# A change to a kernel

A Trainium2 kernel in raw Bass. Each change is traced through the code before it is run; then its result is given, and at the end why.

## The inputs

From the reference program:

~~~python
kernel_name = 'mk_macaron_d1_jaxref_r8_12f43a'
~~~

The reference program's inputs, by name, type and shape:

~~~text
L0_attn_x: float32 [8, 1024, 128]
L0_attn_w_q: float32 [128, 128]
L0_attn_w_k: float32 [128, 128]
L0_attn_w_v: float32 [128, 128]
L0_ffn_input_ids: int32 [2, 64]
L0_ffn_gate_w: float32 [16, 128]
L0_ffn_gate_b: float32 [16]
L0_ffn_w13: float32 [16, 128, 128]
L0_ffn_w2: float32 [16, 128, 64]
L0_ffn_w13_s: float32 [128, 128]
L0_ffn_w2_s: float32 [128, 64]
~~~

## The kernel

This version passes the check below. Parts that the changes do not touch are left out, as marked.

~~~python
from contextlib import ExitStack
import numpy as np
import concourse.bass as bass
from concourse import mybir
P = 128
B, M, D = 8, 1024, 128
INTER, NEXP, TOPK = 64, 16, 4
ROUTE_SCALE = 2.5
EPS = 1e-5
TILE = 512
NB = TILE // P
TILES = B * M // TILE
PAIRS = NEXP * INTER // P
UNITS = PAIRS + 1
QB = M // P
SCORE_SCALE = float(1.0 / np.sqrt(np.float32(D)))
MASKED = -3.0e38
SENTINEL, TAKEN = -3.0e38, 3.0e38
TINY = 1.0e-30
ROUTE = 15
PT_CHUNKS = 12
F32 = mybir.dt.float32
F32R = mybir.dt.float32r
ALU = mybir.AluOpType
ACT = mybir.ActivationFunctionType
AX_X = mybir.AxisListType.X
G_BANK, U_BANK, YT_BANK, Y_BANK, T_BANK = (0, 1), (2, 3), 4, (5, 6), 7
PT_BANK, O_BANK, M_BANK = 4, 6, (5, 7)
STEP_ITEMS = [[("xnT", 0), ("xnT", 1)], [("qkv", 0), ("qkv", 1), ("qkv", 2)], [("qkv", 3), ("qkv", 4), ("qkT", 0)],
              [("qkv", 5), ("qkT", 1)], [("qkv", 6), ("probT", 4), ("qkv", 7)], [("qkT", 2), ("probT", 5)],
              [("qkT", 3), ("probT", 6)], [("probT", 7)]]
SLOTS = [item for step in STEP_ITEMS for item in step]
ITEMS = [item for item in SLOTS if item[0] != "probT"]
def step_items(step):
    items = STEP_ITEMS[step]
    at = items.index(("probT", step)) if step >= NB else 1
    return items[:at], [item for item in items[at:] if item[0] != "probT"]
ROPE_BUFS = 4
LAG = 3
EARLY = 2
COMB_LOADS = 4
def macaron(nc, x, w13T, w2T, wqkvT, gwT, gate_b, ident_d, mask_d, cos_d, sin_d, comb_d, out):
    x_v = x.rearrange("b (n p) d -> p (b n) d", p=P)
    out_v = out.rearrange("b (n p) d -> p (b n) d", p=P)
    with ExitStack() as ctx:
        def sb(name, shape, dt=F32):
            return ctx.enter_context(nc.sbuf_tensor(name, shape, dt))
        def sem(name):
            return ctx.enter_context(nc.semaphore(name))
        bank = ctx.enter_context(nc.psum_tensor("bank", [P, 8, 512], F32))
        X = sb("X", [P, (B + 1) * QB, D])
        ident = sb("ident", [P, P])
        w13_h = sb("w13_h", [P, UNITS * 2 - 1, P], F32R)
        w13_l = sb("w13_l", [P, UNITS * 2 - 1, P], F32R)
# ... lines 55 to 58 left out
        gw_f = sb("gw_f", [P, NEXP])
        gw_hl = sb("gw_hl", [P, 2 * NEXP], F32R)
# ... lines 61 to 118 left out
        w13_f, w2_f = parts["w13"], parts["w2"]
        wqkv_f, mask_f = (parts[n].rearrange("p n c -> p (n c)") for n in ("wqkv", "mask"))
        x_loaded = [sem(f"x_loaded{n}") for n in range(3)]
# ... lines 122 to 125 left out
        consts_set = sem("consts_set")
        gw_hi = sem("gw_hi")
        w13_hi = [sem(f"w13_hi{n}") for n in range(2)]
# ... lines 129 to 131 left out
        gw_split = sem("gw_split")
        w13_split = [sem(f"w13_split{n}") for n in range(2)]
# ... lines 134 to 168 left out
        a_xn_done = sem("a_xn_done")
# ... lines 170 to 179 left out
        qkT_l_done = sem("qkT_l_done")
# ... lines 181 to 187 left out
        attn_done = sem("attn_done")
        early = slice(0, 2 * EARLY), slice(2 * EARLY, 2 * UNITS - 1)
        def wait(eng, s, n):
            if not isinstance(n, int) or n > 0:
                eng.wait_ge(s, n)
        def tile_blocks(T):
            return bass.ds(NB * T, NB)
        def ln_count(T):
            return T + 1 + ln_count.phase
        def ffn_phase(base):
            ln_count.phase = base // TILES
        block = ctx.enter_context(nc.Block())
        @block.sync
        def _(sp):
            def load(dst, src, s):
                sp.dma_start(dst, src).then_inc(s, 16)
# ... lines 204 to 223 left out
            def store(t):
                sp.wait_ge(x_done, TILES + 1 + t)
                sp.dma_start(out_v[:, tile_blocks(t), :], X[:, tile_blocks(t), :]).then_inc(stored, 16)
            def ffn(base, stores):
                comb_rows(base, 0)
                if stores:
                    sp.wait_ge(scores_ready, B * QB)
                else:
                    load(wqkv_f, wqkvT, attn_loaded)
                    load(mask_f, mask_d, attn_loaded)
                    load(cos[:], cos_d, attn_loaded)
                    load(sin[:], sin_d, attn_loaded)
                comb_rows(base + 1, 1)
                with sp.Fori(0, TILES // 2 - 1) as k:
                    for q in range(2):
                        comb_rows(base + 2 * k + 2 + q, q)
                        if stores:
                            store(2 * k + q)
                if stores:
                    store(TILES - 2)
                    store(TILES - 1)
            ffn(0, False)
            sp.wait_ge(scores_ready, (B - 1) * QB)
            ffn(TILES, True)
            sp.wait_ge(stored, 16 * TILES)
        @block.gpsimd
        def _(pool):
            nc.gpsimd.memset(neg_half[:], -0.5).then_inc(consts_set, 1)
            nc.gpsimd.memset(neg_one[:], -1.0).then_inc(consts_set, 1)
            nc.gpsimd.memset(take[:], SENTINEL).then_inc(consts_set, 1)
            nc.gpsimd.memset(biased[:], SENTINEL).then_inc(consts_set, 1)
            nc.gpsimd.memset(X[:, B * QB:, :], 0.0).then_inc(consts_set, 1)
            pool.wait_ge(consts_set, 2)
            def low_half(lo, f, hi, done):
                nc.gpsimd.tensor_tensor(lo, f, hi.bitcast(F32), ALU.subtract).then_inc(done, 1)
            def ffn_rstd(T):
# ... lines 260 to 266 left out
            def ffn_tile(T, q, last):
                for j in range(UNITS):
                    g, k = (q + j) % 2, j % 3
                    if j == 0:
                        wait(pool, h_lo_done, UNITS * T)
                    elif j == PAIRS:
                        pool.wait_ge(h_lo_done, UNITS * T + j)
                    pool.wait_ge(h_hi_done, UNITS * T + j + 1)
                    if j < PAIRS:
                        low_half(h_l[k][:], h[g], h_h[k][:], h_lo_done)
                    else:
                        low_half(h_h[k][INTER:P, :], h[g][0:INTER, :], h_h[k][0:INTER, :], h_lo_done)
                    if j == 2 and not last:
                        ffn_rstd(T + 2)
            def ffn(base):
                ffn_phase(base)
                ffn_rstd(base)
                ffn_rstd(base + 1)
                if base == 0:
                    pool.wait_ge(w13_hi[1], 1)
                    low_half(w13_l[:, early[1], :], w13_f[:, early[1], :], w13_h[:, early[1], :], w13_split[1])
                    pool.wait_ge(w2_hi, 1)
                    low_half(w2_l[:], w2_f, w2_h[:], w2_split)
                ffn_tile(base, 0, False)
                if base == 0:
                    pool.wait_ge(h_lo_done, UNITS)
                    pool.wait_ge(wqkv_hi, 1)
                    low_half(wqkv_l[:], wqkv_f, wqkv_h[:], wqkv_split)
                with pool.Fori(0, TILES // 2 - 1) as k:
                    ffn_tile(base + 2 * k + 1, 1, False)
                    ffn_tile(base + 2 * k + 2, 0, False)
                ffn_tile(base + TILES - 1, 1, True)
                pool.wait_ge(h_lo_done, UNITS * (base + TILES))
            def attn_rstd(b):
                pool.wait_ge(a_var_done, b + 1)
                nc.gpsimd.tensor_tensor(rstd[:], var_eps[:], neg_half[:], ALU.pow).then_inc(a_rstd_done, 1)
# ... lines 303 to 313 left out
            def attn_prep(b, p):
                for n in range(QB):
                    rope(b, p, n)
                attn_rstd(b + 1)
# ... lines 318 to 327 left out
        def _(act):
            def copy(dst, src):
                return nc.scalar.activation(dst, src, ACT.Copy)
            def ffn_xn(T, Tx, n):
                if n == 0:
                    act.wait_ge(neg_shift_done, ln_count(T))
                    wait(act, xnT_ready, T)
                ins = nc.scalar.activation(xn[:, n, :], X[:, bass.ds(NB * Tx + n, 1), :].rearrange("p a d -> p (a d)"),
                                           ACT.Identity, bias=neg_shift[:, n:n + 1], scale=rstd[:, n:n + 1])
                if n == NB - 1:
                    ins.then_inc(xn_done, 1)
            def ffn_xh(T, q):
                act.wait_ge(xnT_ready, T + 1)
                copy(xh[q][:], bank[:, T_BANK, :]).then_inc(xh_done, 1)
            def ffn_gsilu(T):
                act.wait_ge(route_step, ROUTE * T + 4)
                nc.scalar.activation(gsilu[:], logit[:], ACT.Silu).then_inc(gsilu_done, 1)
            def ffn_combT(T, q):
                act.wait_ge(combT_ready, T + 1)
                wait(act, comb_written, 16 * (T - 1))
                copy(combT[q][:], bank[0:NEXP, T_BANK, :]).then_inc(combT_done, 1)
# ... lines 349 to 364 left out
            def ffn_yT(T, q):
                act.wait_ge(down_done, UNITS * (T + 1))
                wait(act, y_ready, T)
                copy(yT, bank[:, Y_BANK[q], :]).then_inc(yT_done, 1)
            def ffn_tile(T, Tx, q, first, last):
                for j in range(UNITS):
                    if j == 0 and not last:
                        ffn_xh(T + 1, 1 - q)
                    if j == 6 and not last:
                        ffn_combT(T + 1, 1 - q)
                    ffn_silu(T, q, j)
                    if j >= 1:
                        ffn_h_hi(T, q, j - 1)
                    elif not first:
                        ffn_h_hi(T - 1, 1 - q, UNITS - 1)
                    if j == 2 and not last:
                        ffn_gsilu(T + 1)
                    if j == LAG and not first:
                        ffn_yT(T - 1, 1 - q)
                    if j >= UNITS - 1 - NB and j < UNITS - 1 and not last:
                        ffn_xn(T + 2, Tx + 2, j - (UNITS - 1 - NB))
            def ffn(base):
                ffn_phase(base)
                start = base == 0
                if start:
                    act.wait_ge(gate_loaded, 16 * 3)
                    copy(gw_hl[:, 0:NEXP], gw_f[:]).then_inc(gw_hi, 1)
                    act.wait_ge(w13_loaded[0], 16)
                    copy(w13_h[:, early[0], :], w13_f[:, early[0], :]).then_inc(w13_hi[0], 1)
                for n in range(NB):
                    ffn_xn(base, 0, n)
                ffn_xh(base, 0)
                if start:
                    act.wait_ge(w13_loaded[1], 16)
                    copy(w13_h[:, early[1], :], w13_f[:, early[1], :]).then_inc(w13_hi[1], 1)
                ffn_gsilu(base)
                for n in range(NB):
                    ffn_xn(base + 1, 1, n)
                if start:
                    act.wait_ge(w2_loaded, 16)
                    copy(w2_h[:], w2_f).then_inc(w2_hi, 1)
                ffn_combT(base, 0)
                ffn_tile(base, 0, 0, True, False)
                if start:
                    act.wait_ge(attn_loaded, 16 * 4)
                    copy(wqkv_h[:], wqkv_f).then_inc(wqkv_hi, 1)
                    copy(mask[:], mask_f).then_inc(consts_rounded, 1)
                    copy(ident_r[:], ident[:]).then_inc(consts_rounded, 1)
                with act.Fori(0, TILES // 2 - 1) as k:
                    ffn_tile(base + 2 * k + 1, 2 * k + 1, 1, False, False)
                    ffn_tile(base + 2 * k + 2, 2 * k + 2, 0, False, False)
                T = base + TILES - 1
                ffn_tile(T, TILES - 1, 1, False, True)
                ffn_h_hi(T, 1, UNITS - 1)
                ffn_yT(T, 1)
            def attn_item(item, b, p):
                kind, n = item
                m = M_BANK[SLOTS.index(item) % 2]
                if kind == "xnT":
                    act.wait_ge(a_xnT_ready, 2 * b + n + 1)
                    copy(xh[n][:], bank[:, m, :]).then_inc(a_xh_done, 1)
                elif kind == "qkv":
                    act.wait_ge(qkv_ready, QB * b + n + 1)
                    copy(qkv[p][:, n, :], bank[:, m, 0:3 * D]).then_inc(qkv_done, 1)
                else:
                    act.wait_ge(qkT_ready, QB // 2 * b + n + 1)
                    copy(qkT_h[p][:, :, 2 * P * n:2 * P * (n + 1)],
                         bank[:, m, :].rearrange("p (w c) -> p w c", w=2)).then_inc(qkT_h_done, 1)
            def attn_exp(b, p, i):
                s, w = i % 2, (i + 1) * P
                act.wait_ge(negmax_done, QB * b + i + 1)
                if i >= 2:
                    act.wait_ge(probT_ready, PT_CHUNKS * b + chunk_index(i - 2, 1) + 1)
                else:
                    wait(act, probT_ready, PT_CHUNKS * (b - 1) + chunk_index(QB - 2 + i, 1) + 1)
                nc.scalar.activation(prob[s][:, 0:w],
                                     bank[:, 2 * s:2 * s + 2, :].rearrange("p a c -> p (a c)")[:, 0:w],
                                     ACT.Exp, bias=negmax[s][:],
                                     accum_out=rowsum[p][:, i:i + 1]).then_inc(exp_done, 1)
            def attn_probT(b, i, c, last):
                s, m = i % 2, chunk_index(i, c)
                blocks = min(4, i + 1 - 4 * c)
                act.wait_ge(probT_ready, PT_CHUNKS * b + m + 1)
                if c == 0 and i >= 2:
                    act.wait_ge(pv_ready, QB * b + i - 1)
                elif c == 0:
                    wait(act, pv_ready, QB * (b - 1) + QB - 1 + i)
                copy(probT[s][:, 4 * c:4 * c + blocks, :].rearrange("p a c -> p (a c)"),
                     bank[:, probT_bank(i, c, last), 0:blocks * P]).then_inc(probT_done, 1)
            def attn_batch(b, p, last):
                for i in range(QB):
                    before, after = ([], []) if last else step_items(i)
                    attn_probT(b, i, 0, last)
                    for item in before:
                        attn_item(item, b + 1, 1 - p)
                    if i >= NB:
                        attn_probT(b, i, 1, last)
                    if i + 1 < QB:
                        attn_exp(b, p, i + 1)
                    elif not last:
                        attn_exp(b + 1, 1 - p, 0)
                    for item in after:
                        attn_item(item, b + 1, 1 - p)
            ffn(0)
            for item in ITEMS:
                attn_item(item, 0, 0)
            attn_exp(0, 0, 0)
            attn_batch(0, 0, False)
            with act.Fori(0, B // 2 - 1) as k:
                attn_batch(2 * k + 1, 1, False)
                attn_batch(2 * k + 2, 0, False)
            attn_batch(B - 1, 1, True)
            ffn(TILES)
        @block.vector
        def _(dve):
            def low_half(lo, f, hi, done):
                nc.vector.tensor_tensor(lo, f, hi.bitcast(F32), ALU.subtract).then_inc(done, 1)
            def ln_stats(blocks, first_block, done, at=0):
                for n in range(blocks):
                    ins = nc.vector.bn_stats(stats[:, at + n, :], X[:, bass.ds(first_block + n, 1), :].rearrange("p a d -> p (a d)"))
                ins.then_inc(done, 1)
# ... lines 486 to 491 left out
            def ln_apply(blocks, first_block, done, at=0):
                for n in range(at, at + blocks):
                    ins = nc.vector.tensor_scalar(xn[:, n, :], X[:, bass.ds(first_block + n - at, 1), :].rearrange("p a d -> p (a d)"),
                                                  mv[:, n, 0:1], rstd[:, n:n + 1], ALU.subtract, ALU.mult)
                ins.then_inc(done, 1)
            def ffn_xl(T, q):
                dve.wait_ge(xh_done, T + 1)
                nc.vector.tensor_tensor(xl[q][:], bank[:, T_BANK, :], xh[q][:].bitcast(F32),
                                        ALU.subtract).then_inc(xl_done, 1)
            def ffn_logit0(T):
                dve.wait_ge(logits_ready, T + 1)
                nc.vector.reduce_sum(logit0[:], bank[:, T_BANK, 0:NB * 2 * NEXP].rearrange("p (n a e) -> p n e a", n=NB, a=2),
                                     AX_X).then_inc(route_step, 1)
            def ffn_clamp(T):
                dve.wait_ge(route_step, ROUTE * T + 1)
                nc.vector.tensor_scalar(near0[:], logit0[:], -TINY, TINY, ALU.max, ALU.min).then_inc(route_step, 1)
            def ffn_near0(T):
                dve.wait_ge(route_step, ROUTE * T + 2)
                nc.vector.tensor_tensor(near0[:], near0[:], logit0[:], ALU.is_equal).then_inc(route_step, 1)
            def ffn_logit(T):
                dve.wait_ge(route_step, ROUTE * T + 3)
                nc.vector.scalar_tensor_tensor(logit[:], near0[:], 2 * TINY, logit0[:], ALU.mult, ALU.add).then_inc(route_step, 1)
            def ffn_recip(T):
                dve.wait_ge(route_step, ROUTE * T + 4)
                nc.vector.reciprocal(rlogit[:], logit[:]).then_inc(route_step, 1)
            def ffn_score(T):
                dve.wait_ge(gsilu_done, T + 1)
                dve.wait_ge(route_step, ROUTE * T + 5)
                nc.vector.tensor_tensor(score[:], gsilu[:], rlogit[:], ALU.mult).then_inc(route_step, 1)
            def ffn_bias(T):
                dve.wait_ge(route_step, ROUTE * T + 6)
                nc.vector.tensor_tensor(biased[:, :, 0:NEXP], score[:],
                                        gb[:].rearrange("p (a e) -> p a e", a=1).to_broadcast([P, NB, NEXP]),
                                        ALU.add).then_inc(route_step, 1)
            def ffn_biased(T):
                dve.wait_ge(route_step, ROUTE * T + 7)
            def ffn_max(T):
                for n in range(NB):
                    ins = nc.vector.max(top8[:, n, :], biased[:, n, 0:NEXP])
                ins.then_inc(route_step, 1)
            def ffn_top(T):
                dve.wait_ge(route_step, ROUTE * T + 8)
                nc.vector.tensor_copy(take[:, :, 0:TOPK], top8[:, :, 0:TOPK]).then_inc(route_step, 1)
            def ffn_take(T):
                dve.wait_ge(route_step, ROUTE * T + 9)
            def ffn_mark(T):
                for n in range(NB):
                    ins = nc.vector.match_replace(marked[:, n, :], take[:, n, :], biased[:, n, :], TAKEN)
                ins.then_inc(route_step, 1)
            def ffn_chosen(T):
                dve.wait_ge(route_step, ROUTE * T + 10)
                nc.vector.tensor_tensor(chosen[:], marked[:, :, 0:NEXP], biased[:, :, 0:NEXP],
                                        ALU.not_equal).then_inc(route_step, 1)
            def ffn_wsel(T):
                dve.wait_ge(route_step, ROUTE * T + 11)
                nc.vector.tensor_tensor(wsel[:], score[:], chosen[:], ALU.mult).then_inc(route_step, 1)
            def ffn_wsum(T):
                dve.wait_ge(route_step, ROUTE * T + 12)
                nc.vector.reduce_sum(wsum[:], wsel[:], AX_X).then_inc(route_step, 1)
            def ffn_rsum(T):
                dve.wait_ge(route_step, ROUTE * T + 13)
                nc.vector.reciprocal(rsum[:], wsum[:]).then_inc(route_step, 1)
            def ffn_comb(T):
                dve.wait_ge(route_step, ROUTE * T + 14)
                wait(dve, combT_ready, T)
                nc.vector.scalar_tensor_tensor(comb[:], wsel[:], ROUTE_SCALE,
                                               rsum[:].rearrange("p (n e) -> p n e", e=1).to_broadcast([P, NB, NEXP]),
                                               ALU.mult, ALU.mult).then_inc(route_step, 1)
# ... lines 560 to 563 left out
            def ffn_h(T, q, j):
                g = (q + j) % 2
                wait(dve, h_lo_done, UNITS * T + j - 1)
                if j < PAIRS:
                    dve.wait_ge(weighted_done, PAIRS * T + j + 1)
                    dve.wait_ge(up_ready, PAIRS * T + j + 1)
                    nc.vector.tensor_tensor(h[g], weighted[j % 2], bank[:, U_BANK[j % 2], :], ALU.mult).then_inc(h_done, 1)
                else:
                    dve.wait_ge(silu_done, UNITS * T + j + 1)
                    nc.vector.tensor_tensor(h[g][0:INTER, :], silu[g][0:INTER, :], bank[INTER:P, G_BANK[g], :],
                                            ALU.mult).then_inc(h_done, 1)
            def ffn_stats(T, Tx, n):
                ins = nc.vector.bn_stats(stats[:, n, :], X[:, bass.ds(NB * Tx + n, 1), :].rearrange("p a d -> p (a d)"))
                if n == NB - 1:
                    ins.then_inc(stats_done, 1)
            def ffn_stats_wait(T):
                dve.wait_ge(stats_done, ln_count(T))
            def ffn_mv(T):
                for n in range(NB):
                    ins = nc.vector.bn_aggr(mv[:, n, :], stats[:, n, :])
                ins.then_inc(mv_done, 1)
            def ffn_var(T):
                dve.wait_ge(mv_done, ln_count(T))
                nc.vector.tensor_scalar_add(var_eps[:, 0:NB], mv[:, 0:NB, 1], EPS).then_inc(var_done, 1)
            def residual(T, Tx):
                dve.wait_ge(y_ready, T + 1)
                xt = X[:, tile_blocks(Tx), :]
                nc.vector.scalar_tensor_tensor(xt, bank[:, YT_BANK, :].rearrange("p (n d) -> p n d", n=NB), 0.5, xt,
                                               ALU.mult, ALU.add).then_inc(x_done, 1)
            def ffn_tile(T, Tx, q, first, last):
                N, L, Lx = T + 1, T + 2, Tx + 2
                if last:
                    for j in range(PAIRS):
                        ffn_weighted(T, q, j)
                        if j == 7 and not first:
                            residual(T - 1, Tx - 1)
                        ffn_h(T, q, j)
                    ffn_h(T, q, PAIRS)
                    return
                ffn_xl(N, 1 - q)
                ffn_weighted(T, q, 0)
                ffn_stats(L, Lx, 0)
                ffn_h(T, q, 0)
                ffn_stats(L, Lx, 1)
                ffn_logit0(N)
                ffn_weighted(T, q, 1)
                ffn_clamp(N)
                ffn_h(T, q, 1)
                ffn_near0(N)
                ffn_stats(L, Lx, 2)
                ffn_stats(L, Lx, 3)
                ffn_logit(N)
                ffn_stats_wait(L)
                ffn_weighted(T, q, 2)
                ffn_mv(L)
                ffn_recip(N)
                ffn_h(T, q, 2)
                ffn_score(N)
                ffn_var(L)
                ffn_bias(N)
                ffn_biased(N)
                ffn_weighted(T, q, 3)
                ffn_max(N)
                ffn_h(T, q, 3)
                ffn_top(N)
                ffn_take(N)
                ffn_weighted(T, q, 4)
                ffn_mark(N)
                ffn_h(T, q, 4)
                ffn_chosen(N)
                ffn_wsel(N)
                ffn_wsum(N)
                ffn_rsum(N)
                ffn_comb(N)
                for j in (5, 6):
                    ffn_weighted(T, q, j)
                    ffn_h(T, q, j)
                ffn_weighted(T, q, 7)
                if not first:
                    residual(T - 1, Tx - 1)
                ffn_h(T, q, 7)
                ffn_h(T, q, 8)
            def ffn(base):
                ffn_phase(base)
                start = base == 0
                if start:
                    dve.wait_ge(x_loaded[0], 16)
                for n in range(NB):
                    ffn_stats(base, 0, n)
                ffn_stats_wait(base)
                ffn_mv(base)
                ffn_var(base)
                if start:
                    dve.wait_ge(gw_hi, 1)
                    low_half(gw_hl[:, NEXP:2 * NEXP], gw_f[:], gw_hl[:, 0:NEXP], gw_split)
                    dve.wait_ge(w13_hi[0], 1)
                    low_half(w13_l[:, early[0], :], w13_f[:, early[0], :], w13_h[:, early[0], :], w13_split[0])
                ffn_xl(base, 0)
                if start:
                    dve.wait_ge(x_loaded[1], 16)
                for n in range(NB):
                    ffn_stats(base + 1, 1, n)
                ffn_logit0(base)
                ffn_clamp(base)
                ffn_stats_wait(base + 1)
                ffn_near0(base)
                ffn_mv(base + 1)
                ffn_logit(base)
                ffn_var(base + 1)
                ffn_recip(base)
                if start:
                    dve.wait_ge(consts_set, 5)
                ffn_score(base)
                ffn_bias(base)
                ffn_biased(base)
                ffn_max(base)
                ffn_top(base)
                ffn_take(base)
                ffn_mark(base)
                ffn_chosen(base)
                ffn_wsel(base)
                ffn_wsum(base)
                ffn_rsum(base)
                ffn_comb(base)
                ffn_tile(base, 0, 0, True, False)
                if start:
                    dve.wait_ge(x_loaded[2], 16)
                with dve.Fori(0, TILES // 2 - 1) as k:
                    ffn_tile(base + 2 * k + 1, 2 * k + 1, 1, False, False)
                    ffn_tile(base + 2 * k + 2, 2 * k + 2, 0, False, False)
                ffn_tile(base + TILES - 1, TILES - 1, 1, False, True)
                residual(base + TILES - 1, TILES - 1)
            def attn_item(item, b, p):
                kind, n = item
                m = M_BANK[SLOTS.index(item) % 2]
                if kind == "xnT":
                    dve.wait_ge(a_xh_done, 2 * b + n + 1)
                    nc.vector.tensor_tensor(xl[n][:], bank[:, m, :], xh[n][:].bitcast(F32),
                                            ALU.subtract).then_inc(a_xl_done, 1)
                elif kind == "qkv":
                    s = n % ROPE_BUFS
                    dve.wait_ge(qkv_done, QB * b + n + 1)
                    wait(dve, rot_done, QB * b + n - ROPE_BUFS + 1)
                    nc.vector.tensor_tensor(rope_c[s][:], qkv[p][:, n, 0:2 * D].rearrange("p (w d) -> p w d", w=2),
                                            cos[:, n, :, :], ALU.mult).then_inc(rope_c_done, 1)
                else:
                    dve.wait_ge(qkT_h_done, QB // 2 * b + n + 1)
                    cols = slice(2 * P * n, 2 * P * (n + 1))
                    nc.vector.tensor_tensor(qkT_l[p][:, :, cols], bank[:, m, :].rearrange("p (w c) -> p w c", w=2),
                                            qkT_h[p][:, :, cols].bitcast(F32), ALU.subtract).then_inc(qkT_l_done, 1)
            def attn_max(b, i):
                s, w = i % 2, (i + 1) * P
                wait(dve, exp_done, QB * b + i - 1)
                dve.wait_ge(scores_ready, QB * b + i + 1)
                nc.vector.reduce_max(negmax[s][:], bank[:, 2 * s:2 * s + 2, :].rearrange("p a c -> p (a c)")[:, 0:w],
                                     AX_X, negate=True).then_inc(negmax_done, 1)
            def attn_rrow(b, p, i):
                dve.wait_ge(exp_done, QB * b + i + 1)
                nc.vector.reciprocal(rrow[p][:, i:i + 1], rowsum[p][:, i:i + 1]).then_inc(rrow_done, 1)
            def attn_residual(b, p, i):
                dve.wait_ge(rrow_done, QB * b + i + 1)
                dve.wait_ge(pv_ready, QB * b + i + 1)
                xb = X[:, bass.ds(QB * b + i, 1), :].rearrange("p a d -> p (a d)")
                nc.vector.scalar_tensor_tensor(xb, bank[:, O_BANK, 0:D], rrow[p][:, i:i + 1], xb,
                                               ALU.mult, ALU.add).then_inc(attn_done, 1)
            def attn_stats(b):
                dve.wait_ge(a_stats_done, 2 * b + 2)
            def attn_ln(b, part):
                if part < 2:
                    ln_stats(NB, QB * b + NB * part, a_stats_done, NB * part)
                elif part == 2:
                    ln_mean_var(QB, b + 1, a_mv_done, a_var_done)
                else:
                    half = part - 3
                    dve.wait_ge(a_rstd_done, b + 1)
                    wait(dve, a_xnT_ready, 2 * (b - 1) + half + 1)
                    ln_apply(NB, QB * b + NB * half, a_xn_done, NB * half)
            def attn_batch(b, p, first, last):
                for i in range(QB):
                    if i >= 1:
                        attn_residual(b, p, i - 1)
                    elif not first:
                        attn_residual(b - 1, 1 - p, QB - 1)
                    if i == 5 and not last:
                        attn_stats(b + 2)
                    if i + 1 < QB:
                        attn_max(b, i + 1)
                    elif not last:
                        attn_max(b + 1, 0)
                    attn_rrow(b, p, i)
                    if not last:
                        for item in sum(step_items(i), []):
                            attn_item(item, b + 1, 1 - p)
                        if i >= 3:
                            attn_ln(b + 2, i - 3)
            ffn(0)
            dve.wait_ge(attn_loaded, 16 * 4)
            dve.wait_ge(x_done, TILES)
            def attn_row_ln(b):
                for part in range(5):
                    if part == 2:
                        attn_stats(b)
                    attn_ln(b, part)
            attn_row_ln(0)
            for item in ITEMS:
                attn_item(item, 0, 0)
            attn_row_ln(1)
            attn_max(0, 0)
            attn_batch(0, 0, True, False)
            with dve.Fori(0, B // 2 - 1) as k:
                attn_batch(2 * k + 1, 1, False, False)
                attn_batch(2 * k + 2, 0, False, False)
            attn_batch(B - 1, 1, False, True)
            attn_residual(B - 1, 1, QB - 1)
            dve.wait_ge(attn_done, B * QB)
            ffn(TILES)
        @block.tensor
        def _(pe):
            def mm(dst, lhsT, rhs, start, stop):
                return nc.tensor.matmul(dst, lhsT, rhs, start=start, stop=stop)
            def mm3(dst, lh, ll, rh, rl, start=True, stop=True):
                mm(dst, lh, rh, start, False)
                mm(dst, lh, rl, False, False)
                return mm(dst, ll, rh, False, stop)
            def ffn_xnT(T):
                pe.wait_ge(xn_done, ln_count(T))
                wait(pe, combT_done, T)
                for n in range(NB):
                    ins = nc.tensor.transpose(bank[:, T_BANK, n * P:(n + 1) * P], xn[:, n, :], ident[:])
                ins.then_inc(xnT_ready, 1)
            def ffn_logits(T, q):
                pe.wait_ge(xl_done, T + 1)
                for n in range(NB):
                    blk, at = slice(n * P, (n + 1) * P), 2 * NEXP * n
                    mm(bank[:, T_BANK, at:at + 2 * NEXP], xh[q][:, blk], gw_hl[:], True, False)
                    ins = mm(bank[:, T_BANK, at:at + NEXP], xl[q][:, blk], gw_hl[:, 0:NEXP], False, True)
                ins.then_inc(logits_ready, 1)
            def ffn_combT(T):
                pe.wait_ge(route_step, ROUTE * (T + 1))
                for n in range(NB):
                    ins = nc.tensor.transpose(bank[0:NEXP, T_BANK, n * P:(n + 1) * P], comb[:, n, :], ident[:])
                ins.then_inc(combT_ready, 1)
            def ffn_y(T):
                pe.wait_ge(yT_done, T + 1)
                wait(pe, x_done, T)
                for n in range(NB):
                    ins = nc.tensor.transpose(bank[:, YT_BANK, n * P:(n + 1) * P], yT[:, n * P:(n + 1) * P], ident[:])
                ins.then_inc(y_ready, 1)
            def ffn_up(T, q, j):
                g, c = (q + j) % 2, j % 2
                if j == 1:
                    wait(pe, h_done, UNITS * T)
                else:
                    wait(pe, silu_done, UNITS * T + j - 1)
                mm3(bank[:, G_BANK[g], :], w13_h[:, 2 * j, :], w13_l[:, 2 * j, :], xh[q][:], xl[q][:]).then_inc(gate_ready, 1)
                if j < PAIRS:
                    if j >= 2:
                        pe.wait_ge(h_done, UNITS * T + j - 1)
                    else:
                        wait(pe, h_done, UNITS * (T - 1) + PAIRS - 1 + j)
                    mm3(bank[:, U_BANK[c], :], w13_h[:, 2 * j + 1, :], w13_l[:, 2 * j + 1, :],
                        xh[q][:], xl[q][:]).then_inc(up_ready, 1)
            def ffn_down(T, q, j):
                pe.wait_ge(h_lo_done, UNITS * T + j + 1)
                if j == 0:
                    wait(pe, yT_done, T - 1)
                Y, k = bank[:, Y_BANK[q], :], j % 3
                if j < PAIRS:
                    mm(Y, w2_h[:, j, :], h_h[k][:], j == 0, False)
                    mm(Y, w2_l[:, j, :], h_h[k][:], False, False)
                    ins = mm(Y, w2_h[:, j, :], h_l[k][:], False, False)
                else:
                    mm(Y, w2_h[:, j, :], h_h[k][:], False, False)
                    ins = mm(Y, w2_l[:, j, :], h_h[k][:], False, True)
                ins.then_inc(down_done, 1)
            def ffn_tile(T, q, first, last, start):
                if not first and not last:
                    ffn_xnT(T + 1)
                for j in range(UNITS):
                    if start and j == EARLY:
                        pe.wait_ge(w13_split[1], 1)
                        pe.wait_ge(w2_split, 1)
                    ffn_up(T, q, j)
                    if first and j == 0:
                        ffn_combT(T)
                        ffn_xnT(T + 1)
                    if j == 6 and not last:
                        ffn_combT(T + 1)
                    if j >= LAG:
                        ffn_down(T, q, j - LAG)
                    elif not first:
                        ffn_down(T - 1, 1 - q, UNITS - LAG + j)
                    if j == (1 if first else 0) and not last:
                        ffn_logits(T + 1, 1 - q)
                    if j == 4 and not first:
                        ffn_y(T - 1)
            def ffn(base):
                ffn_phase(base)
                start = base == 0
                if start:
                    pe.wait_ge(gate_loaded, 16 * 3)
                ffn_xnT(base)
                if start:
                    pe.wait_ge(gw_split, 1)
                ffn_logits(base, 0)
                if start:
                    pe.wait_ge(w13_split[0], 1)
                ffn_tile(base, 0, True, False, start)
                with pe.Fori(0, TILES // 2 - 1) as k:
                    ffn_tile(base + 2 * k + 1, 1, False, False, False)
                    ffn_tile(base + 2 * k + 2, 0, False, False, False)
                T = base + TILES - 1
                ffn_tile(T, 1, False, True, False)
                for j in range(UNITS - LAG, UNITS):
                    ffn_down(T, 1, j)
                ffn_y(T)
            def attn_item(item, b, p, prologue=False):
                kind, n = item
                at = SLOTS.index(item)
                m = M_BANK[at % 2]
                users = [u for u in (ITEMS if prologue else SLOTS) if SLOTS.index(u) % 2 == at % 2]
                kind2, n2 = users[users.index(item) - 1]
                row = b if users.index(item) else b - 1
                if kind2 == "xnT":
                    pe.wait_ge(a_xl_done, 2 * row + n2 + 1)
                elif kind2 == "qkv":
                    wait(pe, qkv_done, QB * row + n2 + 1)
                elif kind2 == "qkT":
                    wait(pe, qkT_l_done, QB // 2 * row + n2 + 1)
                else:
                    wait(pe, probT_done, PT_CHUNKS * (b - 1 if users.index(item) else b - 2) + chunk_index(n2, 1) + 1)
                if kind == "xnT":
                    pe.wait_ge(a_xn_done, 2 * b + n + 1)
                    for a in range(NB):
                        ins = nc.tensor.transpose(bank[:, m, a * P:(a + 1) * P], xn[:, NB * n + a, :], ident[:])
                    ins.then_inc(a_xnT_ready, 1)
                elif kind == "qkv":
                    a, blk = n // NB, slice(n % NB * P, (n % NB + 1) * P)
                    pe.wait_ge(a_xl_done, 2 * b + a + 1)
                    mm3(bank[:, m, 0:3 * D], xh[a][:, blk], xl[a][:, blk], wqkv_h[:], wqkv_l[:]).then_inc(qkv_ready, 1)
                else:
                    pe.wait_ge(rot_done, QB * b + 2 * n + 2)
                    for a in range(2):
                        for w in range(2):
                            c = w * 2 * P + a * P
                            ins = nc.tensor.transpose(bank[:, m, c:c + P], rot[(2 * n + a) % ROPE_BUFS][:, w, :], ident[:])
                    ins.then_inc(qkT_ready, 1)
            def attn_scores(b, p, i):
                s = i % 2
                pe.wait_ge(qkT_l_done, QB // 2 * b + i // 2 + 1)
                wait(pe, exp_done, QB * b + i - 1)
                qs = slice(i * P, (i + 1) * P)
# ... lines 916 to 924 left out
            def attn_probT(b, i, c, last):
                s, m = i % 2, chunk_index(i, c)
                if c == 0:
                    pe.wait_ge(exp_done, QB * b + i + 1)
                if c == 0:
                    wait(pe, probT_done, PT_CHUNKS * (b if i else b - 1) + chunk_index((i - 1) % QB, 0) + 1)
                elif last:
                    if i > NB:
                        pe.wait_ge(probT_done, PT_CHUNKS * b + chunk_index(i - 1, 1) + 1)
                else:
                    users = [u for u in SLOTS if SLOTS.index(u) % 2 == SLOTS.index(("probT", i)) % 2]
                    kind2, n2 = users[users.index(("probT", i)) - 1]
                    if kind2 == "qkv":
                        pe.wait_ge(qkv_done, QB * (b + 1) + n2 + 1)
                    elif kind2 == "qkT":
                        pe.wait_ge(qkT_l_done, QB // 2 * (b + 1) + n2 + 1)
                    else:
                        pe.wait_ge(probT_done, PT_CHUNKS * b + chunk_index(n2, 1) + 1)
                blocks = min(4, i + 1 - 4 * c)
                for a in range(blocks):
                    k0 = (4 * c + a) * P
                    ins = nc.tensor.transpose(bank[:, probT_bank(i, c, last), a * P:(a + 1) * P], prob[s][:, k0:k0 + P], ident[:])
                ins.then_inc(probT_ready, 1)
            def attn_pv(b, p, i):
                s = i % 2
                wait(pe, attn_done, QB * b + i)
                for kb in range(i + 1):
                    if kb % 4 == 0:
                        pe.wait_ge(probT_done, PT_CHUNKS * b + chunk_index(i, kb // 4) + 1)
                    ins = mm(bank[:, O_BANK, 0:D], probT[s][:, kb, :], qkv[p][:, kb, 2 * D:3 * D], kb == 0, kb == i)
                ins.then_inc(pv_ready, 1)
            def attn_batch(b, p, last):
                for i in range(QB):
                    if i + 1 < QB:
                        attn_scores(b, p, i + 1)
                    elif not last:
                        attn_scores(b + 1, 1 - p, 0)
                    before, after = ([], []) if last else step_items(i)
                    attn_probT(b, i, 0, last)
                    for item in before:
                        attn_item(item, b + 1, 1 - p)
                    if i >= NB:
                        attn_probT(b, i, 1, last)
                    for item in after:
                        attn_item(item, b + 1, 1 - p)
                    attn_pv(b, p, i)
            ffn(0)
            pe.wait_ge(wqkv_split, 1)
            pe.wait_ge(consts_rounded, 2)
            pe.wait_ge(x_done, TILES)
            for item in ITEMS:
                attn_item(item, 0, 0, True)
            attn_scores(0, 0, 0)
            attn_batch(0, 0, False)
            with pe.Fori(0, B // 2 - 1) as k:
                attn_batch(2 * k + 1, 1, False)
                attn_batch(2 * k + 2, 0, False)
            attn_batch(B - 1, 1, True)
            pe.wait_ge(attn_done, B * QB)
            ffn(TILES)
def probT_bank(i, c, last):
    return PT_BANK if c == 0 else M_BANK[0 if last else SLOTS.index(("probT", i)) % 2]
def chunk_index(i, c):
    c = min(c, i // 4)
    return i if i < 4 else 4 + 2 * (i - 4) + c
def rope_tables():
    f = np.float32
    i = np.arange(D // 2, dtype=f)
    theta = np.power(f(10000.0), (f(-2.0) * (i - f(1.0)) / f(D)).astype(f)).astype(f)
    ang = (np.arange(M, dtype=f)[:, None] * theta[None, :]).astype(f).astype(np.float64)
    c = np.repeat(np.cos(ang).astype(f), 2, axis=1)
    s = np.repeat(np.sin(ang).astype(f), 2, axis=1)
    s[:, 1::2] *= -1
    scale = np.array([SCORE_SCALE, 1.0])[:, None]
    return [(t.reshape(QB, P, 1, D).astype(np.float64) * scale).astype(f).transpose(1, 0, 2, 3) for t in (c, s)]
def kernel(**inputs):
# ... lines 1001 to 1012 left out
    arrays = {
        "x": a["L0_attn_x"], "w13T": w13T, "w2T": w2T, "wqkvT": wqkvT, "gwT": a["L0_ffn_gate_w"].T,
        "gate_b": np.tile(a["L0_ffn_gate_b"].reshape(1, NEXP), (P, 1)),
# ... lines 1016 to 1019 left out
    args = [nc.dram_tensor(k, v.shape, mybir.dt.from_np(v.dtype), kind="ExternalInput").ap() for k, v in arrays.items()]
    args.append(nc.dram_tensor("comb_rows", (2, NEXP, TILE), F32, kind="Internal").ap())
    args.append(nc.dram_tensor("out_x", (B, M, D), F32, kind="ExternalOutput").ap())
# ... lines 1023 to 1026 left out
~~~

## The check

Each version is built for the chip and then run in the instruction-level simulator with its race detector on. The run must end, and the outputs must be finite and agree with the reference within bounds. A version can fail by a data race, a semaphore race, a deadlock, NaN or inf, wrong values, a read of memory that it has not written, or a refusal by the build. The simulator fills memory that was never written with NaN and refuses most reads of bytes that still belong to an earlier tile.

## Change 1, to the kernel above

~~~diff
--- before.py
+++ after.py
@@ -384,26 +384,24 @@
                     if j >= UNITS - 1 - NB and j < UNITS - 1 and not last:
                         ffn_xn(T + 2, Tx + 2, j - (UNITS - 1 - NB))
             def ffn(base):
-                ffn_phase(base)
                 start = base == 0
                 if start:
+                    ffn_phase(base)
                     act.wait_ge(gate_loaded, 16 * 3)
                     copy(gw_hl[:, 0:NEXP], gw_f[:]).then_inc(gw_hi, 1)
                     act.wait_ge(w13_loaded[0], 16)
                     copy(w13_h[:, early[0], :], w13_f[:, early[0], :]).then_inc(w13_hi[0], 1)
-                for n in range(NB):
-                    ffn_xn(base, 0, n)
-                ffn_xh(base, 0)
-                if start:
+                    for n in range(NB):
+                        ffn_xn(base, 0, n)
+                    ffn_xh(base, 0)
                     act.wait_ge(w13_loaded[1], 16)
                     copy(w13_h[:, early[1], :], w13_f[:, early[1], :]).then_inc(w13_hi[1], 1)
-                ffn_gsilu(base)
-                for n in range(NB):
-                    ffn_xn(base + 1, 1, n)
-                if start:
+                    ffn_gsilu(base)
+                    for n in range(NB):
+                        ffn_xn(base + 1, 1, n)
                     act.wait_ge(w2_loaded, 16)
                     copy(w2_h[:], w2_f).then_inc(w2_hi, 1)
-                ffn_combT(base, 0)
+                    ffn_combT(base, 0)
                 ffn_tile(base, 0, 0, True, False)
                 if start:
                     act.wait_ge(attn_loaded, 16 * 4)
@@ -451,6 +449,22 @@
                     wait(act, pv_ready, QB * (b - 1) + QB - 1 + i)
                 copy(probT[s][:, 4 * c:4 * c + blocks, :].rearrange("p a c -> p (a c)"),
                      bank[:, probT_bank(i, c, last), 0:blocks * P]).then_inc(probT_done, 1)
+            def ffn_prep(i):
+                T = TILES
+                if i == 1:
+                    ffn_phase(T)
+                    act.wait_ge(a_xn_done, 2 * (B + 1))
+                    for n in range(NB):
+                        ffn_xn(T, 0, n)
+                elif i == 2:
+                    ffn_xh(T, 0)
+                elif i == 4:
+                    ffn_gsilu(T)
+                elif i == 5:
+                    for n in range(NB):
+                        ffn_xn(T + 1, 1, n)
+                elif i == 6:
+                    ffn_combT(T, 0)
             def attn_batch(b, p, last):
                 for i in range(QB):
                     before, after = ([], []) if last else step_items(i)
@@ -465,6 +479,8 @@
                         attn_exp(b + 1, 1 - p, 0)
                     for item in after:
                         attn_item(item, b + 1, 1 - p)
+                    if last:
+                        ffn_prep(i)
             ffn(0)
             for item in ITEMS:
                 attn_item(item, 0, 0)
@@ -643,48 +659,51 @@
                     residual(T - 1, Tx - 1)
                 ffn_h(T, q, 7)
                 ffn_h(T, q, 8)
+            def ffn_start():
+                ffn_phase(0)
+                dve.wait_ge(x_loaded[0], 16)
+                for n in range(NB):
+                    ffn_stats(0, 0, n)
+                ffn_stats_wait(0)
+                ffn_mv(0)
+                ffn_var(0)
+                dve.wait_ge(gw_hi, 1)
+                low_half(gw_hl[:, NEXP:2 * NEXP], gw_f[:], gw_hl[:, 0:NEXP], gw_split)
+                dve.wait_ge(w13_hi[0], 1)
+                low_half(w13_l[:, early[0], :], w13_f[:, early[0], :], w13_h[:, early[0], :], w13_split[0])
+                ffn_xl(0, 0)
+                dve.wait_ge(x_loaded[1], 16)
+                for n in range(NB):
+                    ffn_stats(1, 1, n)
+                ffn_logit0(0)
+                ffn_clamp(0)
+                ffn_stats_wait(1)
+                ffn_near0(0)
+                ffn_mv(1)
+                ffn_logit(0)
+                ffn_var(1)
+                ffn_recip(0)
+                dve.wait_ge(consts_set, 5)
+                ffn_score(0)
+                ffn_bias(0)
+                ffn_top4(0)
+                ffn_weights(0)
+            def ffn_top4(T):
+                ffn_biased(T)
+                ffn_max(T)
+                ffn_top(T)
+                ffn_take(T)
+                ffn_mark(T)
+            def ffn_weights(T):
+                ffn_chosen(T)
+                ffn_wsel(T)
+                ffn_wsum(T)
+                ffn_rsum(T)
+                ffn_comb(T)
             def ffn(base):
-                ffn_phase(base)
                 start = base == 0
                 if start:
-                    dve.wait_ge(x_loaded[0], 16)
-                for n in range(NB):
-                    ffn_stats(base, 0, n)
-                ffn_stats_wait(base)
-                ffn_mv(base)
-                ffn_var(base)
-                if start:
-                    dve.wait_ge(gw_hi, 1)
-                    low_half(gw_hl[:, NEXP:2 * NEXP], gw_f[:], gw_hl[:, 0:NEXP], gw_split)
-                    dve.wait_ge(w13_hi[0], 1)
-                    low_half(w13_l[:, early[0], :], w13_f[:, early[0], :], w13_h[:, early[0], :], w13_split[0])
-                ffn_xl(base, 0)
-                if start:
-                    dve.wait_ge(x_loaded[1], 16)
-                for n in range(NB):
-                    ffn_stats(base + 1, 1, n)
-                ffn_logit0(base)
-                ffn_clamp(base)
-                ffn_stats_wait(base + 1)
-                ffn_near0(base)
-                ffn_mv(base + 1)
-                ffn_logit(base)
-                ffn_var(base + 1)
-                ffn_recip(base)
-                if start:
-                    dve.wait_ge(consts_set, 5)
-                ffn_score(base)
-                ffn_bias(base)
-                ffn_biased(base)
-                ffn_max(base)
-                ffn_top(base)
-                ffn_take(base)
-                ffn_mark(base)
-                ffn_chosen(base)
-                ffn_wsel(base)
-                ffn_wsum(base)
-                ffn_rsum(base)
-                ffn_comb(base)
+                    ffn_start()
                 ffn_tile(base, 0, 0, True, False)
                 if start:
                     dve.wait_ge(x_loaded[2], 16)
@@ -738,6 +757,34 @@
                     dve.wait_ge(a_rstd_done, b + 1)
                     wait(dve, a_xnT_ready, 2 * (b - 1) + half + 1)
                     ln_apply(NB, QB * b + NB * half, a_xn_done, NB * half)
+            def ffn_prep(i):
+                T = TILES
+                if i == 0:
+                    ffn_phase(T)
+                    for n in range(NB):
+                        ffn_stats(T, 0, n)
+                    ffn_stats_wait(T)
+                    ffn_mv(T)
+                    ffn_var(T)
+                elif i == 3:
+                    ffn_xl(T, 0)
+                    for n in range(NB):
+                        ffn_stats(T + 1, 1, n)
+                    ffn_stats_wait(T + 1)
+                elif i == 4:
+                    ffn_logit0(T)
+                    ffn_clamp(T)
+                    ffn_mv(T + 1)
+                    ffn_near0(T)
+                    ffn_var(T + 1)
+                    ffn_logit(T)
+                    ffn_recip(T)
+                elif i == 5:
+                    ffn_score(T)
+                    ffn_bias(T)
+                    ffn_top4(T)
+                elif i == 6:
+                    ffn_weights(T)
             def attn_batch(b, p, first, last):
                 for i in range(QB):
                     if i >= 1:
@@ -751,7 +798,9 @@
                     elif not last:
                         attn_max(b + 1, 0)
                     attn_rrow(b, p, i)
-                    if not last:
+                    if last:
+                        ffn_prep(i)
+                    else:
                         for item in sum(step_items(i), []):
                             attn_item(item, b + 1, 1 - p)
                         if i >= 3:
@@ -775,7 +824,6 @@
                 attn_batch(2 * k + 2, 0, False, False)
             attn_batch(B - 1, 1, False, True)
             attn_residual(B - 1, 1, QB - 1)
-            dve.wait_ge(attn_done, B * QB)
             ffn(TILES)
         @block.tensor
         def _(pe):
@@ -844,7 +892,7 @@
                         pe.wait_ge(w13_split[1], 1)
                         pe.wait_ge(w2_split, 1)
                     ffn_up(T, q, j)
-                    if first and j == 0:
+                    if start and j == 0:
                         ffn_combT(T)
                         ffn_xnT(T + 1)
                     if j == 6 and not last:
@@ -858,15 +906,13 @@
                     if j == 4 and not first:
                         ffn_y(T - 1)
             def ffn(base):
-                ffn_phase(base)
                 start = base == 0
                 if start:
+                    ffn_phase(base)
                     pe.wait_ge(gate_loaded, 16 * 3)
-                ffn_xnT(base)
-                if start:
+                    ffn_xnT(base)
                     pe.wait_ge(gw_split, 1)
-                ffn_logits(base, 0)
-                if start:
+                    ffn_logits(base, 0)
                     pe.wait_ge(w13_split[0], 1)
                 ffn_tile(base, 0, True, False, start)
                 with pe.Fori(0, TILES // 2 - 1) as k:
@@ -953,6 +999,16 @@
                         pe.wait_ge(probT_done, PT_CHUNKS * b + chunk_index(i, kb // 4) + 1)
                     ins = mm(bank[:, O_BANK, 0:D], probT[s][:, kb, :], qkv[p][:, kb, 2 * D:3 * D], kb == 0, kb == i)
                 ins.then_inc(pv_ready, 1)
+            def ffn_prep(i):
+                T = TILES
+                if i == 2:
+                    ffn_phase(T)
+                    pe.wait_ge(qkT_l_done, B * QB // 2)
+                    ffn_xnT(T)
+                elif i == 3:
+                    ffn_logits(T, 0)
+                elif i == 7:
+                    ffn_combT(T)
             def attn_batch(b, p, last):
                 for i in range(QB):
                     if i + 1 < QB:
@@ -967,6 +1023,8 @@
                         attn_probT(b, i, 1, last)
                     for item in after:
                         attn_item(item, b + 1, 1 - p)
+                    if last:
+                        ffn_prep(i)
                     attn_pv(b, p, i)
             ffn(0)
             pe.wait_ge(wqkv_split, 1)
@@ -980,7 +1038,6 @@
                 attn_batch(2 * k + 1, 1, False)
                 attn_batch(2 * k + 2, 0, False)
             attn_batch(B - 1, 1, True)
-            pe.wait_ge(attn_done, B * QB)
             ffn(TILES)
 def probT_bank(i, c, last):
     return PT_BANK if c == 0 else M_BANK[0 if last else SLOTS.index(("probT", i)) % 2]
~~~

### Trace

1. Hunks in order.
 - ACT `ffn`: the prologue (`ffn_xn`, `ffn_xh`, `ffn_gsilu`, `ffn_combT`, `ffn_phase`) becomes start-only.
 - ACT `ffn_prep(i)`: does that prologue for T = 16 at steps 1, 2, 4, 5, 6 of the last attention batch. It touches xn, xh[0], gsilu, combT[0] and bank 7.
 - DVE `ffn_start`, `ffn_top4`, `ffn_weights`: the old prologue regrouped for base 0.
 - DVE `ffn_prep(i)`: stats, mv, var, xl and routing for T = 16 and stats for 17, at steps 0, 3, 4, 5, 6. `dve.wait_ge(attn_done, B * QB)` goes.
 - PE `ffn_tile`: `if first and j == 0` becomes `if start and j == 0`, guarding `ffn_combT(T)` and `ffn_xnT(T + 1)`.
 - PE `ffn`: `ffn_xnT(base)` and `ffn_logits(base, 0)` become start-only.
 - PE `ffn_prep(i)`: `ffn_xnT(T)` at 2, `ffn_logits(T, 0)` at 3, `ffn_combT(T)` at 7. `pe.wait_ge(attn_done, B * QB)` goes.

2. Constants: TILES = 8·1024/512 = 16, UNITS = 9, QB = 8. The second FFN covers T = 16..31, with phase 1, so `ln_count(16)` = 18. In phase 0 the stats run to L = 16 (from tile 14's `T + 2`), making 17 increments of stats_done. The first phase-1 group makes it 18, which agrees.

3. Does the base-0 prologue change? On DVE, `ffn_start` repeats the old order with base = 0, including `ffn_biased` through `ffn_comb`. ACT's statements run in the old order under one `if start`. On PE, `start` equals `first` for base 0. The first FFN issues what it issued before.

4. Is bank 7 free when PE step 2 writes it? In the last batch `probT_bank` gives 4 for chunk 0 and `M_BANK[0]` = 5 for chunk 1, so bank 7 is unused there. Earlier users are the odd slots: qkT 3 at slot 15 and probT 7 at slot 17. The former is covered by `pe.wait_ge(qkT_l_done, B * QB // 2)` = 32. The latter's ACT read is covered by PE's own probT_done wait in `attn_pv(6, p, 7)`, earlier in its stream. Bank 7 is handed over in order.

5. Is xn free for ACT at step 1? The last DVE writer is `attn_ln(8, 3..4)` in batch 6; each part increments a_xn_done, 18 in all for rows 0..8. `act.wait_ge(a_xn_done, 2 * (B + 1))` is 18. Row 8's own write waits for a_xnT_ready 15 and 16, so row 7's transposes have finished. The accesses to xn are ordered.

6. Could DVE overwrite var_eps or mv at step 0 while Pool still reads row 8's? `attn_ln(8, 3)` already made DVE wait for a_rstd_done 9, and Pool increments that on the reading instruction. The mv reads are earlier on DVE's own queue, and step 0's `ffn_stats_wait(T)`, whose count is incremented by a later DVE `bn_stats`, shows them complete before `ffn_mv(T)` writes mv. `ffn_rstd` and `ln_mean_var` are partly left out, so the rstd writer is not traced further.

7. Row 0 of X is read at DVE step 0. It was written by `attn_residual(0, …)`. PE's `wait(pe, attn_done, QB * b + i)` before each PV and DVE's later pv_ready waits carry that completion back to DVE. The removed attn_done waits are thus not needed for the early blocks.

8. Does the last attention batch itself progress?
 - DVE step 0 feeds Pool's rstd, then ACT step 1 does xn(16), making xn_done 18. PE step 2 transposes, taking xnT_ready from 16 to 17.
 - ACT step 2 does xh, making xh_done 17; DVE step 3 does xl. By then PE has issued pv(2) and scores(4), which that DVE step needs first. PE step 3 then passes `xl_done >= 17`.
 - DVE step 4 brings route_step to 240 + 4, then recip to 245. ACT step 4 needs 244, DVE step 5 needs gsilu_done 17.
 - ACT step 6 waits for combT_ready 17, which PE issues only at step 7. Before it PE needs `exp_done` for i = 7, which ACT issues before its `ffn_prep(6)`, and probT_done of (6,0) and (6,1), also earlier on ACT. DVE step 6 brings route_step to 255 = 15·17. PE step 7 passes, ACT resumes, and copies probT 7 afterwards.
 The batch ends.

9. Do the second FFN's first matmuls meet a live bank? `ffn_up(16, 0, 0)` writes bank 0 and bank 2. The scores there were read by `attn_exp(7, 1, 6)` and `(7, 1, 7)`, and PE's `attn_probT` waited for exp_done of both. The counter waits `silu_done >= 143` and `h_done >= 142` are already met by tile 15. This passes.

10. Does every block of the old prologue reappear? The old PE sequence for base 16 was xnT(16), logits(16), up(0), combT(16), xnT(17). The new `ffn_prep` has xnT(16), logits(16) and combT(16). Where is xnT(17)? `ffn_tile(16, 0, True, False, False)` offers two sites: `if not first and not last: ffn_xnT(T + 1)` is skipped because first is true, and `if start and j == 0` is skipped because start is false. The next call is in the loop's `ffn_tile(17, …)`, and that one is `ffn_xnT(18)`. Tile 17 is never transposed ahead of that.

11. Following the consumers. After step 2 of the batch xnT_ready stands at 17. ACT enters `ffn_tile(16, 0, 0, True, False)` and at j = 0 calls `ffn_xh(17, 1)`, that is `act.wait_ge(xnT_ready, 18)`. Only `ffn_xnT` increments xnT_ready, so ACT stops. DVE enters `ffn_xl(17, 1)` with `xh_done >= 18`, which ACT alone would supply, and stops. PE runs j = 0 (up 0; no down since first), then j = 1: `wait(pe, h_done, UNITS * T)` = 144 is met by tile 15, and `h_done >= 9·15 + 8` = 143 for the up bank too. It then reaches `ffn_logits(17, 1)` with `xl_done >= 18`, which DVE would supply. PE waits on DVE, DVE on ACT, ACT on PE, whose next xnT lies behind this wait. No other engine increments any of the three.

12. Could a loop trip shift the count so that 18 arrives? Phase 0 gives xnT(0), xnT(1) in tile 0 and xnT(T + 1) for T = 1..14, sixteen in all. The attention transposes use `a_xnT_ready`, a different semaphore. The total before the stall is 17 on every schedule.

13. Weighing. The missing transpose is certain on every schedule and stops three engines in the second FFN's first tile. The early accesses to xn, bank 7, X and var_eps are ordered by printed waits; buffer sharing in the left-out allocations cannot be judged, and no printed line gives an earlier race. The forecast is a run that never ends, with ACT waiting for xnT_ready 18.

Verdict before the run: it deadlocks (chance of passing: 3 in 100).

### Result

The version deadlocked.

~~~text
DeadlockException: Deadlock detected!
simulate(): machine quiescent with 47 timeline(s) still parked — deadlock:
  core 0 I-140: parked on SemWait { wait: SyncWait { sync_type: semaphore, id: 134, ant_name: Some("combT_done"), wait_mode: sem_ge_imm, wait_value: Some(18), wait_reg: None }, receive_overhead_ns: 0 }
  core 0 I-1835: parked on SemWait { wait: SyncWait { sync_type: semaphore, id: 127, ant_name: Some("xnT_ready"), wait_mode: sem_ge_imm, wait_value: Some(18), wait_reg: None }, receive_overhead_ns: 8 }
  core 0 I-3946: parked on SemWait { wait: SyncWait { sync_type: semaphore, id: 128, ant_name: Some("xh_done"), wait_mode: sem_ge_imm, wait_value: Some(18), wait_reg: None }, receive_overhead_ns: 7 }
  core 0 I-6382: parked on SemWait { wait: SyncWait { sync_type: semaphore, id: 129, ant_name: Some("xl_done"), wait_mode: sem_ge_imm, wait_value: Some(18), wait_reg: None }, receive_overhead_ns: 29 }
[cut]
~~~

## Trying a fix

Steps 10 and 11 already found this fault. `xnT_ready`, `xh_done` and `xl_done`, all parked at 18, are the cycle of ACT, DVE and PE; `combT_done` 18 waits downstream of it. A repair must restore `ffn_xnT(17)` alone, because `ffn_prep(7)` already issues `ffn_combT(16)`.

~~~diff
--- before.py
+++ after.py
@@ -895,4 +895,5 @@
                     if start and j == 0:
                         ffn_combT(T)
+                    if first and j == 0:
                         ffn_xnT(T + 1)
                     if j == 6 and not last:
~~~

For T = 17 the restored transpose waits for `xn_done` 19 and `combT_done` 17, both supplied by ACT steps 5 and 6 of the last batch. It raises `xnT_ready` to 18 before `ffn_logits(17, 1)`, as in the original order. The first FFN is unchanged. The remaining risk is a race over storage shared in left-out allocations, since the preparation overlaps attention and two `attn_done` waits are gone; the printed handovers look sound. Chance of passing: 87 in 100.

The patched version passed the check.

The run confirms that `ffn_xnT(17)` is enough to end the stall, with the check clean afterwards; the patched version was not run on a chip. The patch cures the fault and keeps the moved preparation of tile 16; tile 17's transposes stay after `ffn_up(16, 0, 0)`, as before the change. After `ffn_combT(T)` in `ffn_prep(7)` is another place for the call, not run.

## Why change 1 failed

In the starting kernel, `if first and j == 0` protected these lines: both FFNs ran the transposes of tile 1 or tile 17 there before `ffn_logits` needed their result. The rule: an engine must not wait for a count whose missing increment depends, directly or through other engines, on an instruction that the engine issues only after that wait or never issues. A chip would hang as well; the Trainium skill's page on debugging hangs names an unsatisfiable set of semaphore waits as a cause.

The trace in hindsight. Steps 10 and 11 decided it: listing the old PE prologue call by call showed the call without a site, and following its consumers gave the three engines' waits. The counts of steps 8 and 12 hold on a recount. The result agrees with step 8 that the last attention batch ends, since the printed waits belong to the stall at tile 17. Step 6 rested partly on the left-out `ffn_rstd` and `ln_mean_var` and said so; the patched version, which keeps those early accesses, settles that doubt for the simulator only. The trace did not foresee the parked wait on combT_done, likely the DMA side in the left-out `comb_rows` and a consequence of the same stall.

To carry over. When a prologue is moved into an earlier phase and its guard changes from "first tile" to "start of the kernel", list every call under the old guard and find each one's new site. Then count the semaphore it increments up to the first consumer's wait.
